# A change to a kernel

A Trainium2 kernel in Tile. Each change is traced through the code before it is run; then its result is given, and at the end why.

## The inputs

From the reference program:

~~~python
kernel_name = 'mk_xattn_seq_d1_seqx_r4_c4c494'
~~~

The reference program's inputs, by name, type and shape:

~~~text
x: float32 [32, 128, 512]
ctx_2048: float32 [32, 128, 512]
L0_xattn_ln1_w: float32 [512]
L0_xattn_ln1_b: float32 [512]
L0_xattn_ln2_w: float32 [512]
L0_xattn_ln2_b: float32 [512]
L0_xattn_maa_x: float32 [512]
L0_xattn_maa_w1: float32 [512, 160]
L0_xattn_maa_w2: float32 [5, 32, 512]
L0_xattn_maa_stack: float32 [5, 512]
L0_xattn_time_decay: float32 [512]
L0_xattn_decay_w1: float32 [512, 64]
L0_xattn_decay_w2: float32 [64, 512]
L0_xattn_faaaa: float32 [32, 16]
L0_xattn_Wr: float32 [512, 512]
L0_xattn_Wk: float32 [512, 512]
L0_xattn_Wv: float32 [512, 512]
L0_xattn_Wg: float32 [512, 512]
L0_xattn_Wo: float32 [512, 512]
L0_xattn_gn_w: float32 [512]
L0_xattn_gn_b: float32 [512]
L0_xattn_ffn_maa_k: float32 [512]
L0_xattn_ffn_maa_r: float32 [512]
L0_xattn_ffn_Wk: float32 [512, 512]
L0_xattn_ffn_Wr: float32 [512, 512]
L0_xattn_ffn_Wv: float32 [512, 512]
~~~

## The kernel

This version passes the check below.

~~~python
from contextlib import ExitStack
from itertools import chain
import concourse.bass as bass
import concourse.tile as tile
from concourse import mybir
from concourse.masks import make_identity
from concourse._compat import with_exitstack
F32 = mybir.dt.float32
I32 = mybir.dt.int32
AF = mybir.ActivationFunctionType
ALU = mybir.AluOpType
AX = mybir.AxisListType
P = 128
B, L, E = 32, 128, 512
H, S = 32, 16
NE = E // P
HE = P // S
GB = 4
NG = B // GB
N = GB * L
T2 = L // 2
DH = 8
NDH = S // DH
XM = 32
XD = 64
EPS = 1e-5
V_LN1W, V_LN1B, V_LN2W, V_LN2B, V_MAAX, V_MAA, V_TD, V_GNW, V_GNB, V_FK, V_FR = (
    0, 1, 2, 3, 4, 5, 10, 11, 12, 13, 14)
NV = 15
@with_exitstack
def rwkv6_block(ctx: ExitStack, tc: tile.TileContext, x, prev, s0, vecs, u, maa_w1, maa_w2,
                decay_w1, decay_w2, wr, wk, wv, wg, wo, fk, fr, fv, out):
    nc = tc.nc
    const = ctx.enter_context(tc.tile_pool(name="const", bufs=1))
    big = ctx.enter_context(tc.tile_pool(name="big", bufs=1))
    small = ctx.enter_context(tc.tile_pool(name="small", bufs=1))
    ps = ctx.enter_context(tc.tile_pool(name="ps", bufs=4, space=bass.MemoryType.PSUM))
    pacc = ctx.enter_context(tc.tile_pool(name="pacc", bufs=1, space=bass.MemoryType.PSUM))
    psc = ctx.enter_context(tc.tile_pool(name="psc", bufs=2, space=bass.MemoryType.PSUM))
    def load_x(g, which):
        xt = big.tile([P, GB, E], F32, tag="x", bufs=2, name=f"x{which}_{g}")
        nc.sync.dma_start(out=xt, in_=x[g * GB : (g + 1) * GB].rearrange("b t e -> t b e"))
        return xt
    def weight(ap, name):
        t = big.tile([P, NE, E], F32, tag="wt", bufs=2, name=name)
        nc.sync.dma_start(out=t, in_=ap.rearrange("(c p) o -> p c o", p=P))
        return t
    data = [dict() for _ in range(NG)]
    data[0]["x"] = load_x(0, 0)
    vec = const.tile([P, NV, NE], F32, name="vec")
    nc.sync.dma_start(out=vec, in_=vecs)
    pv = const.tile([P, 2, NE, B], F32, name="pv")
    nc.sync.dma_start(out=pv, in_=prev)
    u_sb = const.tile([P, S], F32, name="u_sb")
    for b in range(GB):
        nc.sync.dma_start(out=u_sb[b * H : (b + 1) * H, :], in_=u)
    w1_sb = const.tile([P, NE, 5 * XM], F32, name="w1_sb")
    nc.sync.dma_start(out=w1_sb, in_=maa_w1.rearrange("(c p) o -> p c o", p=P))
    w2a = const.tile([4 * XM, E], F32, name="w2a")
    nc.sync.dma_start(out=w2a, in_=maa_w2[0 : 4 * XM, :])
    w2b = const.tile([XM, E], F32, name="w2b")
    nc.sync.dma_start(out=w2b, in_=maa_w2[4 * XM : 5 * XM, :])
    dw1_sb = const.tile([P, NE, XD], F32, name="dw1_sb")
    nc.sync.dma_start(out=dw1_sb, in_=decay_w1.rearrange("(c p) o -> p c o", p=P))
    dw2_sb = const.tile([XD, E], F32, name="dw2_sb")
    nc.sync.dma_start(out=dw2_sb, in_=decay_w2)
    ident = const.tile([P, P], F32, name="ident")
    make_identity(nc, ident)
    mhalf = const.tile([P, GB], F32, name="mhalf")
    nc.gpsimd.memset(mhalf, -0.5)
    def rsqrt(x, name):
        y = small.tile([P, P], F32, tag="rsy", name=f"rsy_{name}")
        t = small.tile([P, P], F32, tag="rst", name=f"rst_{name}")
        nc.vector.tensor_scalar(t.bitcast(I32), x.bitcast(I32), 1, None, ALU.logical_shift_right)
        nc.vector.tensor_scalar(y.bitcast(I32), t.bitcast(I32), -1.0, float(0x5F3759DF), ALU.mult, ALU.add)
        for _ in range(3):
            nc.vector.tensor_tensor(t, y, y, ALU.mult)
            nc.vector.scalar_tensor_tensor(t, t, -0.5, x, ALU.mult, ALU.mult)
            nc.vector.scalar_tensor_tensor(y, t, 1.5, y, ALU.add, ALU.mult)
        return y
    def col(v, e):
        return vec[:, v, e : e + 1]
    def bt(ap):
        return ap.rearrange("p (b t) -> p b t", t=L)
    def layernorm_T(g, src, xh, vw, vb, which):
        stats = small.tile([P, GB, 6], F32, tag="stats", bufs=2, name=f"stats{which}_{g}")
        mv = small.tile([P, GB, 2], F32, tag="mv", bufs=2, name=f"mv{which}_{g}")
        for b in range(GB):
            nc.vector.bn_stats(stats[:, b, :], src[:, b, :])
            nc.vector.bn_aggr(mv[:, b, :], stats[:, b, :])
            if b % 2:
                yield
        rstd = small.tile([P, GB], F32, tag="rstd", bufs=2, name=f"rstd{which}_{g}")
        nc.vector.tensor_scalar(rstd, mv[:, :, 1], EPS, None, ALU.add)
        nc.gpsimd.tensor_tensor(rstd, rstd, mhalf, ALU.pow)
        nb = small.tile([P, GB], F32, tag="nb", bufs=2, name=f"nb{which}_{g}")
        nc.vector.scalar_tensor_tensor(nb, mv[:, :, 0], -1.0, rstd, ALU.mult, ALU.mult)
        for b in range(GB):
            nc.scalar.activation(xh[:, b, :], src[:, b, :], AF.Identity, bias=nb[:, b : b + 1],
                                 scale=rstd[:, b : b + 1])
        yield
        xnT = big.tile([P, NE * GB, L + 1], F32, tag="xnT", bufs=1, name=f"xnT{which}_{g}")
        nc.scalar.copy(xnT[:, :, 0].rearrange("p (e b) -> p e b", b=GB),
                       pv[:, 1 - which, :, g * GB : (g + 1) * GB])
        for e in range(NE):
            pt = ps.tile([P, N], F32, tag="ps", name=f"pt{which}_{g}_{e}")
            for b in range(GB):
                nc.tensor.transpose(pt[:, b * L : (b + 1) * L], xh[:, b, e * P : (e + 1) * P], ident)
            nc.scalar.activation(xnT[:, e * GB : (e + 1) * GB, 1 : L + 1], bt(pt), AF.Identity,
                                 bias=col(vb, e), scale=col(vw, e))
            yield
        sx = big.tile([P, NE, N], F32, tag="sx", bufs=1, name=f"sx{which}_{g}")
        nc.vector.tensor_tensor(
            sx.rearrange("p e (b t) -> p (e b) t", t=L), xnT[:, :, 0:L], xnT[:, :, 1 : L + 1], ALU.subtract)
        return xnT, sx
    def mixtile(name):
        return big.tile([P, NE, N], F32, tag="xmix", bufs=3, name=name)
    def mix(g, name, xnT, sx, v):
        o = mixtile(f"{name}_{g}")
        for e in range(NE):
            nc.vector.scalar_tensor_tensor(bt(o[:, e, :]), bt(sx[:, e, :]), col(v, e),
                                           xnT[:, e * GB : (e + 1) * GB, 1 : L + 1], ALU.mult, ALU.add)
        return o
    def project(g, name, w, xin):
        for e in range(NE):
            p = ps.tile([P, N], F32, tag="ps", name=f"{name}_{g}_{e}")
            for c in range(NE):
                nc.tensor.matmul(p, lhsT=w[:, c, e * P : (e + 1) * P], rhs=xin[:, c, :],
                                 start=(c == 0), stop=(c == NE - 1))
            yield e, p
    def to_lanes(dst, src):
        for e in range(NE):
            for b in range(GB):
                q = b * H + e * HE
                nc.sync.dma_start(out=dst[q : q + HE, :, :], in_=src[:, e, b * L : (b + 1) * L])
    def front(g, d):
        xt = d["x"]
        wkt = weight(wk, f"wk_{g}")
        xnT, sx = yield from layernorm_T(g, xt, xt, V_LN1W, V_LN1B, 0)
        yield
        xin = mix(g, "xin", xnT, sx, V_MAAX)
        pm = ps.tile([P, N], F32, tag="ps", name=f"pm_{g}")
        for c in range(NE):
            nc.tensor.matmul(pm, lhsT=w1_sb[:, c, 0 : 4 * XM], rhs=xin[:, c, :],
                             start=(c == 0), stop=(c == NE - 1))
        pm2 = ps.tile([P, N], F32, tag="ps", name=f"pm2_{g}")
        for c in range(NE):
            nc.tensor.matmul(pm2[0:XM, :], lhsT=w1_sb[:, c, 4 * XM : 5 * XM], rhs=xin[:, c, :],
                             start=(c == 0), stop=(c == NE - 1))
        yield
        tha = small.tile([4 * XM, N], F32, tag="tha", name=f"tha_{g}")
        nc.scalar.activation(tha, pm, AF.Tanh)
        thb = small.tile([XM, N], F32, tag="thb", name=f"thb_{g}")
        nc.scalar.activation(thb, pm2[0:XM, :], AF.Tanh)
        yield
        def mixed(m):
            x5 = mixtile(f"x5_{g}_{m}")
            lo, w2 = (tha[m * XM : (m + 1) * XM, :], w2a[m * XM : (m + 1) * XM, :]) if m < 4 else (thb, w2b)
            for e in range(NE):
                pp = ps.tile([P, N], F32, tag="ps", name=f"px_{g}_{m}_{e}")
                nc.tensor.matmul(pp, lhsT=w2[:, e * P : (e + 1) * P], rhs=lo, start=True, stop=True)
                nc.vector.scalar_tensor_tensor(x5[:, e, :], pp, col(V_MAA + m, e), sx[:, e, :], ALU.add, ALU.mult)
                yield
            x5v = x5.rearrange("p e (b t) -> p (e b) t", t=L)
            nc.vector.tensor_tensor(x5v, x5v, xnT[:, :, 1 : L + 1], ALU.add)
            return x5
        x5 = yield from mixed(1)
        yield
        pd = ps.tile([P, N], F32, tag="ps", name=f"pd_{g}")
        for c in range(NE):
            nc.tensor.matmul(pd[0:XD, :], lhsT=dw1_sb[:, c, :], rhs=x5[:, c, :], start=(c == 0), stop=(c == NE - 1))
        dlo = small.tile([XD, N], F32, tag="dlo", name=f"dlo_{g}")
        nc.scalar.activation(dlo, pd[0:XD, :], AF.Tanh)
        yield
        ev = mixtile(f"wT_{g}")
        for e in range(NE):
            p = ps.tile([P, N], F32, tag="ps", name=f"pw_{g}_{e}")
            nc.tensor.matmul(p, lhsT=dw2_sb[:, e * P : (e + 1) * P], rhs=dlo, start=True, stop=True)
            nc.scalar.activation(ev[:, e, :], p, AF.Exp, bias=col(V_TD, e))
            yield
        nc.scalar.activation(ev, ev, AF.Exp, scale=-1.0)
        d["w"] = big.tile([P, S, L], F32, tag="w", bufs=1, name=f"w_{g}")
        to_lanes(d["w"], ev)
        yield
        for m, name, w, nxt in ((0, "k", wkt, wv), (2, "v", None, wr), (3, "r", None, wg)):
            wt, wnext = (w or wnext), weight(nxt, f"wt{m}_{g}")
            x5 = yield from mixed(m)
            yield
            ev = mixtile(f"{name}T_{g}")
            for e, p in project(g, f"p{name}", wt, x5):
                yield
                nc.scalar.copy(ev[:, e, :], p)
                yield
            d[name] = big.tile([P, S, L], F32, tag=name, bufs=2, name=f"{name}_{g}")
            to_lanes(d[name], ev)
            yield
        x5 = yield from mixed(4)
        yield
        gate = d["gate"] = big.tile([P, NE, N], F32, tag="gate", bufs=2, name=f"gate_{g}")
        for e, p in project(g, "pg", wnext, x5):
            yield
            th = small.tile([P, N], F32, tag="th", name=f"thg_{g}_{e}")
            nc.scalar.activation(th, p, AF.Tanh, scale=0.5)
            nc.vector.scalar_tensor_tensor(gate[:, e, :], th, 1.0, p, ALU.add, ALU.mult)
            yield
    def wkv(g, d, side, total):
        r, k, v, w = d["r"], d["k"], d["v"], d["w"]
        pair = lambda ap: ap.rearrange("p c (n j) -> p c n j", j=2)
        r2, k2, v2, w2 = pair(r), pair(k), pair(v), pair(w)
        st = small.tile([P, S, S], F32, tag="st", bufs=2, name=f"st_{g}")
        nc.sync.dma_start(out=st, in_=s0[g * P : (g + 1) * P, :].rearrange("p (k d) -> p k d", d=S))
        qq = mixtile(f"rk_{g}").rearrange("p e (q t) -> p (e q) t", t=L)
        nc.vector.tensor_tensor(qq, r, k, ALU.mult)
        rk = small.tile([P, L], F32, tag="rk", name=f"rks_{g}")
        nc.vector.tensor_scalar(rk, qq[:, 0, :], u_sb[:, 0:1], None, ALU.mult)
        for q in range(1, S):
            nc.vector.scalar_tensor_tensor(rk, qq[:, q, :], u_sb[:, q : q + 1], rk, ALU.mult, ALU.add)
        pp = small.tile([P, S, T2], F32, tag="pp", name=f"pp_{g}")
        nc.vector.tensor_tensor(pp, r2[:, :, :, 1], k2[:, :, :, 0], ALU.mult)
        a10 = small.tile([P, T2], F32, tag="a10", name=f"a10_{g}")
        nc.vector.tensor_reduce(a10, pp.rearrange("p k n -> p n k"), AX.X, ALU.add)
        w01 = small.tile([P, S, T2], F32, tag="w01", name=f"w01_{g}")
        nc.vector.memset(w01[:, :, 0:1], 0.0)
        nc.vector.tensor_tensor(w01[:, :, 1:T2], w2[:, :, 0 : T2 - 1, 0], w2[:, :, 0 : T2 - 1, 1], ALU.mult)
        nc.vector.tensor_tensor(k2[:, :, :, 0], k2[:, :, :, 0], w2[:, :, :, 1], ALU.mult)
        nc.vector.tensor_tensor(r2[:, :, :, 1], r2[:, :, :, 1], w2[:, :, :, 0], ALU.mult)
        ysb = d["y"] = big.tile([P, GB * H, S], F32, tag="y", bufs=1, name=f"y_{g}")
        done, units = 0, NDH * (S + 1)
        for dh in range(NDH):
            ds = slice(dh * DH, (dh + 1) * DH)
            acc = pacc.tile([P, DH, P], F32, tag="acc", name=f"acc_{g}_{dh}")
            for q in range(S + 1):
                rm = big.tile([P, DH, L], F32, tag="rm", bufs=2, name=f"rm_{g}_{dh}_{q}")
                rm2 = pair(rm)
                if q < S:
                    sc = psc.tile([P, DH, T2], F32, tag="sc", name=f"sc_{g}_{dh}_{q}")
                    nc.scalar.copy(sc, w01[:, q : q + 1, :].to_broadcast([P, DH, T2]))
                    am = big.tile([P, DH, L], F32, tag="am", bufs=1, name=f"am_{g}_{dh}_{q}")
                    am2 = pair(am)
                    nc.gpsimd.tensor_tensor(am, v[:, ds, :], k[:, q : q + 1, :].to_broadcast([P, DH, L]), ALU.mult)
                    a = big.tile([P, DH, T2], F32, tag="a", bufs=2, name=f"a_{g}_{dh}_{q}")
                    nc.scalar.copy(a[:, :, 0], st[:, q, ds])
                    nc.gpsimd.tensor_tensor(a[:, :, 1:T2], am2[:, :, 0 : T2 - 1, 0], am2[:, :, 0 : T2 - 1, 1], ALU.add)
                    scf = sc.rearrange("p d n -> p (d n)")
                    nc.vector.tensor_tensor_scan(scf, scf, a.rearrange("p d n -> p (d n)"), 0.0, ALU.mult, ALU.add)
                    nc.vector.tensor_tensor(
                        rm2, sc.unsqueeze(3).to_broadcast([P, DH, T2, 2]),
                        r2[:, q : q + 1, :, :].to_broadcast([P, DH, T2, 2]), ALU.mult)
                else:
                    nc.vector.tensor_tensor(rm, v[:, ds, :], rk.unsqueeze(1).to_broadcast([P, DH, L]), ALU.mult)
                    am = big.tile([P, DH, L], F32, tag="am", bufs=1, name=f"am_{g}_{dh}_{q}")
                    nc.vector.tensor_tensor(am[:, :, 0:T2], v2[:, ds, :, 0],
                                            a10.unsqueeze(1).to_broadcast([P, DH, T2]), ALU.mult)
                    nc.vector.tensor_tensor(rm2[:, :, :, 1], rm2[:, :, :, 1], am[:, :, 0:T2], ALU.add)
                for i in range(DH):
                    nc.tensor.matmul(acc[:, i, :], lhsT=rm[:, i, :], rhs=ident, is_transpose=True,
                                     start=(q == 0 and i % 4 == 0), stop=(q == S), skip_group_check=True)
                done += 1
                for _ in range(total * done // units - total * (done - 1) // units):
                    next(side, None)
            nc.scalar.copy(ysb.rearrange("p l d -> p d l")[:, ds, :], acc)
        for _ in side:
            pass
    def norm(g, d):
        y = d["y"]
        m1 = small.tile([P, P], F32, tag="m1", name=f"m1_{g}")
        nc.vector.tensor_reduce(m1, y, AX.X, ALU.add)
        nc.vector.tensor_scalar(m1, m1, 1.0 / S, None, ALU.mult)
        nc.vector.tensor_tensor(y, y, m1.unsqueeze(2).to_broadcast([P, P, S]), ALU.subtract)
        yield
        sq = mixtile(f"sq_{g}").rearrange("p e (l d) -> p (e l) d", d=S)
        nc.scalar.activation(sq, y, AF.Square)
        yield
        m2 = small.tile([P, P], F32, tag="m2", name=f"m2_{g}")
        nc.vector.tensor_reduce(m2, sq, AX.X, ALU.add)
        nc.vector.tensor_scalar(m2, m2, 1.0 / S, EPS, ALU.mult, ALU.add)
        rs = rsqrt(m2, f"gn_{g}")
        nc.vector.tensor_tensor(y, y, rs.unsqueeze(2).to_broadcast([P, P, S]), ALU.mult)
        yield
        yf = y.rearrange("p l d -> p (l d)")
        att = d["att"] = mixtile(f"att_{g}")
        for e in range(NE):
            pt = ps.tile([P, N], F32, tag="ps", name=f"pa_{g}_{e}")
            for b in range(GB):
                q = b * E + e * P
                nc.tensor.transpose(pt[:, b * L : (b + 1) * L], yf[:, q : q + P], ident)
            nc.scalar.activation(att[:, e, :], pt, AF.Identity, bias=col(V_GNB, e), scale=col(V_GNW, e))
            yield
    def back(g, d):
        wot = weight(wo, f"wo_{g}")
        x1 = load_x(g, 1)
        att, gate = d["att"], d["gate"]
        nc.vector.scalar_tensor_tensor(att, att, 0.5, gate, ALU.mult, ALU.mult)
        fkt = weight(fk, f"fk_{g}")
        yield
        for b in range(GB):
            p = ps.tile([P, E], F32, tag="ps", name=f"po_{g}_{b}")
            for c in range(NE):
                nc.tensor.matmul(p, lhsT=att[:, c, b * L : (b + 1) * L], rhs=wot[:, c, :],
                                 start=(c == 0), stop=(c == NE - 1))
            yield
            nc.vector.tensor_tensor(x1[:, b, :], p, x1[:, b, :], ALU.add)
            yield
        xh = mixtile(f"xh_{g}")
        xnT, sx = yield from layernorm_T(g, x1, xh, V_LN2W, V_LN2B, 1)
        yield
        xk = mix(g, "xk", xnT, sx, V_FK)
        frt = weight(fr, f"fr_{g}")
        yield
        kk = mixtile(f"kk_{g}")
        for e, p in project(g, "pk", fkt, xk):
            yield
            nc.scalar.activation(kk[:, e, :], p, AF.Relu)
            nc.scalar.activation(kk[:, e, :], kk[:, e, :], AF.Square)
            yield
        xr = mix(g, "xr", xnT, sx, V_FR)
        fvt = weight(fv, f"fv_{g}")
        yield
        for b in range(GB):
            p = ps.tile([P, E], F32, tag="ps", name=f"pr_{g}_{b}")
            for c in range(NE):
                nc.tensor.matmul(p, lhsT=xr[:, c, b * L : (b + 1) * L], rhs=frt[:, c, :],
                                 start=(c == 0), stop=(c == NE - 1))
            th = small.tile([P, E], F32, tag="th", name=f"thr_{g}_{b}")
            nc.scalar.activation(th, p, AF.Tanh, scale=0.5)
            yield
            p = ps.tile([P, E], F32, tag="ps", name=f"pv_{g}_{b}")
            for c in range(NE):
                nc.tensor.matmul(p, lhsT=kk[:, c, b * L : (b + 1) * L], rhs=fvt[:, c, :],
                                 start=(c == 0), stop=(c == NE - 1))
            yield
            nc.vector.scalar_tensor_tensor(th, th, 1.0, p, ALU.add, ALU.mult)
            nc.vector.scalar_tensor_tensor(x1[:, b, :], th, 0.5, x1[:, b, :], ALU.mult, ALU.add)
            nc.sync.dma_start(out=out[g * GB + b], in_=x1[:, b, :])
            yield
    n_front = 0
    for _ in front(0, data[0]):
        n_front += 1
    n_back = 45
    for g in range(NG):
        parts, total = [], 0
        if g > 0:
            parts += [norm(g - 1, data[g - 1]), back(g - 1, data[g - 1])]
            total += n_back
        if g + 1 < NG:
            def nxt(g=g):
                data[g + 1]["x"] = load_x(g + 1, 0)
                yield from front(g + 1, data[g + 1])
            parts.append(nxt())
            total += n_front
        wkv(g, data[g], chain(*parts), total)
    for _ in chain(norm(NG - 1, data[NG - 1]), back(NG - 1, data[NG - 1])):
        pass
def kernel(**inputs):
    import numpy as np
    import concourse.bacc as bacc
    from concourse.bass_utils import run_bass_kernel_spmd
    a = {n.removeprefix("L0_xattn_"): np.asarray(v) for n, v in inputs.items()}
    ctx = a["ctx_2048"]
    tiles = lambda v: v.reshape(v.shape[:-1] + (NE, P))
    vecs = np.stack([a["ln1_w"], a["ln1_b"], a["ln2_w"], a["ln2_b"], a["maa_x"], *a["maa_stack"],
                     a["time_decay"], a["gn_w"], a["gn_b"], a["ffn_maa_k"], a["ffn_maa_r"]])
    arrays = {
        "x": a["x"],
        "prev": tiles(ctx[:, 0:2, :]).transpose(3, 1, 2, 0),
        "s0": ctx[:, 2 : 2 + S, :].reshape(B * H, S * S),
        "vecs": tiles(vecs).transpose(2, 0, 1),
        "u": a["faaaa"],
        "maa_w1": a["maa_w1"],
        "maa_w2": a["maa_w2"].reshape(5 * XM, E),
        "decay_w1": a["decay_w1"],
        "decay_w2": a["decay_w2"],
    }
    for n, m in (("wr", "Wr"), ("wk", "Wk"), ("wv", "Wv"), ("wg", "Wg"), ("wo", "Wo"),
                 ("fk", "ffn_Wk"), ("fr", "ffn_Wr"), ("fv", "ffn_Wv")):
        arrays[n] = a[m].T
    arrays = {f"in_{n}": np.ascontiguousarray(v) for n, v in arrays.items()}
    nc = bacc.Bacc("TRN2", target_bir_lowering=False, num_devices=1)
    args = [nc.dram_tensor(n, v.shape, mybir.dt.from_np(v.dtype), kind="ExternalInput").ap()
            for n, v in arrays.items()]
    args.append(nc.dram_tensor("out_0", (B, L, E), F32, kind="ExternalOutput").ap())
    with tile.TileContext(nc) as tc:
        rwkv6_block(tc, *args)
    r = run_bass_kernel_spmd(nc, [arrays], core_ids=[0])
    return r.results[0]["out_0"]
~~~

## The check

Each version is built for the chip and then run in the instruction-level simulator with its race detector on. The run must end, and the outputs must be finite and agree with the reference within bounds. A version can fail by a data race, a semaphore race, a deadlock, NaN or inf, wrong values, a read of memory that it has not written, or a refusal by the build. The simulator fills memory that was never written with NaN and refuses most reads of bytes that still belong to an earlier tile. Tile gives a tile its slot at its first write; tiles of one tag take their slots in the order in which the code first writes them, while other ready work may be reordered; a deadlock over slots is found when the kernel is built.

## Change 1, to the kernel above

~~~diff
--- before.py
+++ after.py
@@ -203,27 +203,38 @@
             nc.scalar.activation(th, p, AF.Tanh, scale=0.5)
             nc.vector.scalar_tensor_tensor(gate[:, e, :], th, 1.0, p, ALU.add, ALU.mult)
             yield
-    def wkv(g, d, side, total):
-        r, k, v, w = d["r"], d["k"], d["v"], d["w"]
-        pair = lambda ap: ap.rearrange("p c (n j) -> p c n j", j=2)
-        r2, k2, v2, w2 = pair(r), pair(k), pair(v), pair(w)
+    def pair(ap):
+        return ap.rearrange("p c (n j) -> p c n j", j=2)
+    def prep(g, d):
+        r, k, w = d["r"], d["k"], d["w"]
+        r2, k2, w2 = pair(r), pair(k), pair(w)
         st = small.tile([P, S, S], F32, tag="st", bufs=2, name=f"st_{g}")
         nc.sync.dma_start(out=st, in_=s0[g * P : (g + 1) * P, :].rearrange("p (k d) -> p k d", d=S))
         qq = mixtile(f"rk_{g}").rearrange("p e (q t) -> p (e q) t", t=L)
         nc.vector.tensor_tensor(qq, r, k, ALU.mult)
-        rk = small.tile([P, L], F32, tag="rk", name=f"rks_{g}")
+        yield
+        rk = small.tile([P, L], F32, tag="rk", bufs=2, name=f"rks_{g}")
         nc.vector.tensor_scalar(rk, qq[:, 0, :], u_sb[:, 0:1], None, ALU.mult)
         for q in range(1, S):
             nc.vector.scalar_tensor_tensor(rk, qq[:, q, :], u_sb[:, q : q + 1], rk, ALU.mult, ALU.add)
+            if q % 5 == 0:
+                yield
         pp = small.tile([P, S, T2], F32, tag="pp", name=f"pp_{g}")
         nc.vector.tensor_tensor(pp, r2[:, :, :, 1], k2[:, :, :, 0], ALU.mult)
-        a10 = small.tile([P, T2], F32, tag="a10", name=f"a10_{g}")
+        a10 = small.tile([P, T2], F32, tag="a10", bufs=2, name=f"a10_{g}")
         nc.vector.tensor_reduce(a10, pp.rearrange("p k n -> p n k"), AX.X, ALU.add)
-        w01 = small.tile([P, S, T2], F32, tag="w01", name=f"w01_{g}")
+        yield
+        w01 = small.tile([P, S, T2], F32, tag="w01", bufs=2, name=f"w01_{g}")
         nc.vector.memset(w01[:, :, 0:1], 0.0)
         nc.vector.tensor_tensor(w01[:, :, 1:T2], w2[:, :, 0 : T2 - 1, 0], w2[:, :, 0 : T2 - 1, 1], ALU.mult)
         nc.vector.tensor_tensor(k2[:, :, :, 0], k2[:, :, :, 0], w2[:, :, :, 1], ALU.mult)
         nc.vector.tensor_tensor(r2[:, :, :, 1], r2[:, :, :, 1], w2[:, :, :, 0], ALU.mult)
+        d.update(st=st, rk=rk, a10=a10, w01=w01)
+        yield
+    def wkv(g, d, sides):
+        r, k, v = d["r"], d["k"], d["v"]
+        r2, v2 = pair(r), pair(v)
+        st, rk, a10, w01 = d["st"], d["rk"], d["a10"], d["w01"]
         ysb = d["y"] = big.tile([P, GB * H, S], F32, tag="y", bufs=1, name=f"y_{g}")
         done, units = 0, NDH * (S + 1)
         for dh in range(NDH):
@@ -256,11 +267,14 @@
                     nc.tensor.matmul(acc[:, i, :], lhsT=rm[:, i, :], rhs=ident, is_transpose=True,
                                      start=(q == 0 and i % 4 == 0), stop=(q == S), skip_group_check=True)
                 done += 1
-                for _ in range(total * done // units - total * (done - 1) // units):
-                    next(side, None)
+                for side, total, share in sides:
+                    upto = lambda n: min(total, int(total * n / (share * units)))
+                    for _ in range(upto(done) - upto(done - 1)):
+                        next(side, None)
             nc.scalar.copy(ysb.rearrange("p l d -> p d l")[:, ds, :], acc)
-        for _ in side:
-            pass
+        for side, _, _ in sides:
+            for _ in side:
+                pass
     def norm(g, d):
         y = d["y"]
         m1 = small.tile([P, P], F32, tag="m1", name=f"m1_{g}")
@@ -333,23 +347,24 @@
             nc.vector.scalar_tensor_tensor(x1[:, b, :], th, 0.5, x1[:, b, :], ALU.mult, ALU.add)
             nc.sync.dma_start(out=out[g * GB + b], in_=x1[:, b, :])
             yield
-    n_front = 0
-    for _ in front(0, data[0]):
-        n_front += 1
-    n_back = 45
+    def first(g):
+        if g > 0:
+            data[g]["x"] = load_x(g, 0)
+        yield from front(g, data[g])
+        yield from prep(g, data[g])
+    def last(g):
+        yield from norm(g, data[g])
+        yield from back(g, data[g])
+    n_first = sum(1 for _ in first(0))
+    n_last = 45
     for g in range(NG):
-        parts, total = [], 0
+        sides = []
         if g > 0:
-            parts += [norm(g - 1, data[g - 1]), back(g - 1, data[g - 1])]
-            total += n_back
+            sides.append((last(g - 1), n_last, 1.0))
         if g + 1 < NG:
-            def nxt(g=g):
-                data[g + 1]["x"] = load_x(g + 1, 0)
-                yield from front(g + 1, data[g + 1])
-            parts.append(nxt())
-            total += n_front
-        wkv(g, data[g], chain(*parts), total)
-    for _ in chain(norm(NG - 1, data[NG - 1]), back(NG - 1, data[NG - 1])):
+            sides.append((first(g + 1), n_first, 0.85))
+        wkv(g, data[g], sides)
+    for _ in last(NG - 1):
         pass
 def kernel(**inputs):
     import numpy as np
~~~

### Trace

1. Diff, in order.
   - `pair` becomes a helper of the block.
   - The head of `wkv` becomes the generator `prep(g, d)`. It touches `st`, `xmix` (`rk_g`), `rk`, `pp`, `a10`, `w01`, and in-place `k2` and `r2`. Tags `rk`, `a10` and `w01` go to `bufs=2`.
   - `wkv` takes `sides` and reads `st, rk, a10, w01` from `d`.
   - The advance loop steps each side by its own rate, with drains afterwards.
   - `first` is load, front and prep; `last` is norm and back. For g>0 the two are now interleaved, where `chain(*parts)` ran them one after the other. Both use `ps` (4), `xmix` (3), `xnT` (1), `sx` (1), `wt` (2), `x` (2) and `th` (1), and through `layernorm_T` `stats`, `mv`, `rstd` and `nb` (2 each).

2. Space. Do the extra buffers fit?
   - Growth is `rk` 512 + `a10` 256 + `w01` 16·64·4 = 4096, so 4864 B.
   - const: 256+1024+64+2560+2048+2048+1024+2048+512+32 = 11616.
   - big: x 16384, wt 16384, xnT 8256, sx 8192, xmix 24576, w 8192, k/v/r 49152, gate 16384, y 8192, rm 8192, am 4096, a 4096 = 172096.
   - small: rsy+rst 1024, stats 192, mv/rstd/nb 192, tha/thb/dlo/th 8192, st 2048, rk 1024, pp 4096, a10 512, w01 8192, m1+m2 1024 = 26496.
   - Total 210208 B. The Trainium skill's SBUF page gives about 208 KiB usable. It fits with about 2,600 B left.

3. `prep` data. Are the names written before `wkv` reads them? `sum(1 for _ in first(0))` runs `first(0)` to its end, including `d.update(st=st, rk=rk, a10=a10, w01=w01)`. For g+1, the drain `for _ in side` ends `first(g+1)` before `wkv(g+1)`. While `wkv(g)` reads `r_g` and `k_g`, `prep(g+1)` changes `r_{g+1}` and `k_{g+1}`, which are other slots of `bufs=2` tags. The order of the operations is unchanged: `pp` reads the raw k before k is scaled. No new operand form appears. This closes.

4. Yields of `first`.
   - `layernorm_T`: 2 (b = 1, 3), 1, 4 = 7. Then the front: 8; 9 after pm2; 10 after thb; `mixed(1)` 11–14; 15; 16; ev 17–20; 21.
   - Each of k, v, r: 4+1+8+1 = 14, reaching 35, 49, 63.
   - `mixed(4)` 64–67; 68; gate 69–76.
   - prep: 77, then q = 5, 10, 15 for 78–80, then 81, 82.
   - `n_first` = 82. Side rate: int(82n/28.9).

5. Yields of `last`.
   - norm: 3+4 = 7. back: 8; po 9–16; layernorm 17–23; 24; 25 (xk, frt); pk 26–33; 34 (xr); the last loop 35–46.
   - The real count is 46 against `n_last = 45`. The drain runs the remainder, so the constant costs nothing. Rate: int(45n/34).

6. Early units of `wkv(1)`, the first with both sides.
   - Unit 1: last 1, first 1–2. Unit 2: first reaches 5, so `xnT0_2` gets the single `xnT` slot at step 4. Unit 3: first reaches 8, where the front's sx is computed at step 8.
   - Last reads of `xnT0_2`: `nc.vector.tensor_tensor(x5v, x5v, xnT[:, :, 1 : L + 1], ALU.add)` inside `mixed(4)`, which is step 68. `sx0_2` is read inside `mixed(4)` too, up to step 67.
   - xmix order is sq, att (unit 4), xin, x5_1 and onward. att holds one slot until po ends at step 16, leaving two for the front, which needs an x5 and an ev together. No cycle there.
   - `wt`: wk_2, then wo_0, then fk_0 waiting for either to free, then wv. wo_0 frees after po, and wk_2 after its projection. No cycle there either.

7. Middle units. When does `last(0)` ask for the single `xnT` slot?
   - Step 20 opens with `xnT = big.tile([P, NE * GB, L + 1], F32, tag="xnT", bufs=1, ...)` and its first write, the `nc.scalar.copy` of pv.
   - 45·15/34 = 19.85 gives 19; 45·16/34 = 21.18 gives 21. So steps 20 and 21 fall in unit 16.
   - After unit 15, first stands at int(42.56) = 42. Steps 43–68 still read `xnT0_2` and lie later in the code. `xnT1_0` can therefore get its slot only after `first(2)` step 68.

8. Could the scheduler simply run the front's steps 43–68 first? Other ready work may be reordered, so the test is whether those steps need a slot behind blocked work.
   - In units 16–18 `last(0)` runs steps 20–23. Each writes a `ps` tile `pt1_0_e` by four transposes, which need only `xh`. Its sole reader is `nc.scalar.activation(xnT[:, e * GB : ..., 1 : L + 1], bt(pt), ...)`, and that writes `xnT1_0`. None of the four can be released before `xnT1_0` has its slot.
   - Unit 17 gives int(22.5) = 22 and unit 18 gives int(23.82) = 23, so all four `pt1` tiles are taken by unit 18. `ps` has `bufs=4`: all its slots are held.
   - After unit 18 the front is at int(51.07) = 51. Its later `px_2_3_e` and `px_2_4_e` tiles (`mixed(4)` is steps 64–67) come after the `pt1` tiles in tag order and need `ps`. They wait for the `pt1` tiles, those wait for `xnT1_0`, it waits for `xnT0_2`'s release, and that needs `mixed(4)`. The cycle is closed.

9. Is the cycle dependent on `ps` alone? No. `xk_0` (`xmix`, step 25) comes at unit 19, since 45·19/34 = 25.1. The front is then at int(51.07) = 51 from unit 18, so `x5_2_4` (step 64) is first written after it in tag order. `xk_0` reads `xnT1_0` and cannot be written first, so `x5_2_4` cannot get a slot and `xnT0_2` is never released. `sx` has the same shape: `sx1_0` is at step 24 while `sx0_2` is read up to step 67.

10. Could `wkv(0)` fail earlier? At g=0 `sides` holds only `first(1)`, and only `wkv` itself runs beside it, with `rm`, `am`, `a`, `y`, `psc` and `pacc`. prep's `rk_1` takes an `xmix` slot after the front's mix tiles; nothing blocks it.

11. Weighing. The data flow of `prep`, the space and the yield counts all close. The interleaving asks for the one-slot tag `xnT` from `last(0)` while `first(2)` still has reads of it behind further `ps` and `xmix` tiles. Order within a tag makes this certain, independent of timing, and it arises at build time before any value is computed. The forecast is a deadlock over slots found by the build.

Verdict before the run: it deadlocks (chance of passing: 3 in 100).

### Result

The version deadlocked.

~~~text
DeadlockException: Deadlock detected!
Tile xnT1_0_2044 (needed by I-2045, InstTensorCopy from kernel.py::103) is waiting for a slot of tag 'xnT' of pool 'big' (bufs=1); all of that tag's slots are held by xnT0_2_1519.
Tile x1_1_2935 (needed by I-2936, InstDMACopy from kernel.py::42) is waiting for a slot of tag 'x' of pool 'big' (bufs=2); all of that tag's slots are held by x0_3_2686, x1_0_1725.
Tile a_2_0_2_2748 (needed by I-2749, InstTensorCopy from kernel.py::253) is waiting for a slot of tag 'a' of pool 'big' (bufs=2); all of that tag's slots are held by a_2_0_0_2669, a_2_0_1_2705.
Tile sc_2_0_2_2744 (needed by I-2745, InstTensorCopy from kernel.py::248) is waiting for a slot of tag 'sc' of pool 'psc' (bufs=2); all of that tag's slots are held by sc_2_0_0_2665, sc_2_0_1_2701.
Tile w01_4_4953 (needed by I-4954, InstMemset from kernel.py::228) is waiting for a slot of tag 'w01' of pool 'small' (bufs=2); all of that tag's slots are held by w01_2_2533, w01_3_3743.
Tile st_4_4903 (needed by I-4904, InstDMACopy from kernel.py::212) is waiting for a slot of tag 'st' of pool 'small' (bufs=2); all of that tag's slots are held by st_2_2483, st_3_3693.
Tile px_2_3_0_2141 (needed by I-2142, InstMatmult from kernel.py::161) is waiting for a slot of tag 'ps' of pool 'ps' (bufs=4); all of that tag's slots are held by pt1_0_0_2046, pt1_0_1_2052, pt1_0_2_2082, pt1_0_3_2115.
Tile wt3_2_2138 (needed by I-2139, InstDMACopy from kernel.py::46) is waiting for a slot of tag 'wt' of pool 'big' (bufs=2); all of that tag's slots are held by fk_0_1728, wt2_2_1954.
If the tiles on a line above must be live at the same time, raise bufs= for their tag or give some of them another tag.
  line 397, in kernel: with tile.TileContext(nc) as tc:
~~~

## Trying a fix

Steps 7 and 8 found it: xnT1_0_2044 waits for the xnT slot of xnT0_2_1519, while px_2_3_0_2141, on the way to its last reader, waits for the four ps slots under pt1_0_0_2046 to pt1_0_3_2115. The two sides need consecutive windows.

~~~diff
--- before.py
+++ after.py
@@ -268,10 +268,10 @@
                                      start=(q == 0 and i % 4 == 0), stop=(q == S), skip_group_check=True)
                 done += 1
-                for side, total, share in sides:
-                    upto = lambda n: min(total, int(total * n / (share * units)))
+                for side, total, lo, hi in sides:
+                    upto = lambda n: min(total, max(0, int(total * (n - lo * units) / ((hi - lo) * units))))
                     for _ in range(upto(done) - upto(done - 1)):
                         next(side, None)
             nc.scalar.copy(ysb.rearrange("p l d -> p d l")[:, ds, :], acc)
-        for side, _, _ in sides:
+        for side, _, _, _ in sides:
             for _ in side:
                 pass
@@ -357,11 +357,11 @@
         yield from back(g, data[g])
     n_first = sum(1 for _ in first(0))
-    n_last = 45
+    n_last = 46
     for g in range(NG):
         sides = []
         if g > 0:
-            sides.append((last(g - 1), n_last, 1.0))
+            sides.append((last(g - 1), n_last, 0.0, 0.35))
         if g + 1 < NG:
-            sides.append((first(g + 1), n_first, 0.85))
+            sides.append((first(g + 1), n_first, 0.35 if g > 0 else 0.0, 0.9))
         wkv(g, data[g], sides)
     for _ in last(NG - 1):
~~~

At unit 12 of 34, `last` has made all 46 steps and `first` int(0.43) = 0, so tags shared by the sides keep the passing kernel's order. `prep` stays inside `first`, and `first` ends at unit 31. No tile grows: the total remains 210208 B. The remaining risk is a hidden fault around `rk`, `a10` or `w01` in the moved `prep`, though each has two slots for two live groups. Chance of passing: 93 in 100.

The patched version passed the check.

The pass confirms that consecutive windows remove the slot cycle, and shows nothing of a chip, where the patched version was not run. The patch cures the fault but orders more than the `xnT` cycle asks for: steps 35 to 46 of `last(g - 1)` use neither `xnT` nor `sx`, and now also come before `first(g + 1)`. They still share `ps`, `xmix`, `wt`, `x` and `th` with it, and a version that interleaves only them was not run. It gives up interleaving the two sides and keeps the moved `prep`. `n_last = 46` and the bound 0.9 were not tested alone.

## Why change 1 failed

The deciding rule is the check's statement that tiles of one tag are first written in code order, together with `bufs=1` for `xnT` and `bufs=4` for the pool `ps` in the code. Other ready work may be reordered, but not past that order.

The original kernel was protected by `chain(*parts)`, which ran `norm` and `back` of one group to their end before `nxt` began the next group's front.

On a chip. The build stops while the instructions are being ordered, so no program exists and nothing reaches a chip.

The trace in hindsight. Steps 7 and 8 decided it, and the cycle they give holds. Two details in them are inexact. Of steps 43 to 68 in step 7, only 50 to 54 and 64 to 68 read `xnT0_2` or `sx0_2`, with the last read of `xnT0_2` in step 68. In step 8, `px_2_3_0` and `px_2_3_1` belong to front steps 50 and 51, so they are already in unit 18, but after step 23 of `last(0)` and so still behind the four `pt1` tiles. The patched version keeps the moved `prep` and the doubled `rk`, `a10` and `w01`, which supports step 3, and it leaves every tile size as it was, so its pass also bears out step 2's finding that the tiles fit. The further `xmix` and `sx` cycles of step 9 follow from the code, but the message names neither tag, and they were not run apart from the `xnT` cycle. The consecutive windows remove them as well.

To carry over. When two generators that ran one after the other are interleaved, list every tag both use. For each such tag, beginning with those of `bufs=1`, compare the step where one generator requests a slot with the step of the last read of the other's tile that must free it, and check whether that read needs slots of a shared tag queued behind the blocked work.
